# Graph edge convolution with batch norm, per-node maximum, residual and layer norm

A Trainium2 kernel in raw Bass, and a series of changes to it. Each change is traced through the code, then its result is given.

The kernel folds batch-norm statistics into the edge network's weights and writes per-node tables to DRAM. It then steps through the edge list in two halves at once. Pool gathers source rows by indirect DMA into `xs` and later `xb`, PE transposes and multiplies them, ACT applies the ReLU and builds one-hot selectors, and DVE keeps running maxima and normalises finished node groups. SP streams the keys, table windows and outputs. If `in_order` is not set, every engine takes an `Else` branch, and there the edges are handled tile by tile. All ordering between engines is by explicit semaphores with counted waits.

## The inputs

The reference program's inputs, by name, type and shape:

~~~text
x: float32 [6250, 64]
src: int32 [200000]
dst: int32 [200000]
L0_gnn_gamma: float32 [64]
L0_gnn_beta: float32 [64]
L0_gnn_W1: float32 [128, 128]
L0_gnn_b1: float32 [128]
L0_gnn_W2: float32 [128, 64]
L0_gnn_b2: float32 [64]
~~~

## The kernel

This version passes the check below. Parts that the changes do not touch are left out, as marked.

~~~python
import concourse.bass as bass
import concourse.mybir as mybir
import numpy as np
from contextlib import ExitStack
def edge_conv_program(nc, x, src, dst, gamma, beta, W1, b1, W2, b2, out):
    f32, i32, bf16 = mybir.dt.float32, mybir.dt.int32, mybir.dt.bfloat16
    ALU, ACT, AX = mybir.AluOpType, mybir.ActivationFunctionType, mybir.AxisListType
    P = 128
    N, C = x.shape
    E = src.shape[0]
    HID = W1.shape[1]
    C1 = C + 1
    TG = 4
    GE = TG * P
    WI = 2
    WE = WI * GE
    SL = 42
    NPC = 3
    SR = SL * NPC
    WB = 7
    NI = -(-E // (2 * WE)) * WI
    NW = -(-(NI // WI) // WB) * WB
    NI = NW * WI
    S = NW * WE
    BASE = (0, E - S)
    TILES = S // P
    SB = 112
    NB = TILES // SB
    PN, TN = P, -(-N // P)
    LR = N - (PN - 1) * TN
    XG = -(-TN // TG)
    TH = -(-TN // 2)
    AG = -(-TH // TG)
    AU = 2 * AG - (TN % 2 if TH % TG == 1 else 0)
    AS = 4
    NOH = 14
    AHEAD = 5
    PICKED = 28
    REST = 8
    NX = 12
    NXB = 8
    NS = 4
    LB = NW - WB
    GROUPS = [(w, w + WB) for w in range(0, LB, WB)] + [(LB, NW - 2), (NW - 2, NW - 1), (NW - 1, NW)]
    ROWS = 64 + SL
    SCALE = -(2.0 ** 112)
    EPS = 1e-5
    FAR = 1.0e6
    GT = -(-E // P)
    ND = 6
    assert C == 64 and HID == P and S <= E < 2 * S and TILES == NB * SB and 0 < LR < TN and PN * TN <= N + SL and TN == 2 * TH - 1 and NW <= P
    assert E - S >= 1 and 2 * S - E >= GE and SB % TG == 0
    total = PICKED * TN
    picked, fill, tiles = [], [], 0
    for k in range(NI):
        if tiles == (len(picked) + 1) * TN:
            picked.append(k + 1)
        want = total * max(k - 1, 0) // (NI - REST) - tiles
        fill.append(max(0, min(want, 9, (len(picked) + 1) * TN - tiles, total - tiles)))
        tiles += fill[k]
    ahead = [min(total, max(sum(fill[0:k + 1]) + AHEAD if k else 0, min(k, 2) * NOH // 2)) for k in range(NI + 1)]
    gathered = [k for k in range(NI) if k not in picked]
    ends = {w1 * WI + 2: (n, w0 % WB, w0 % WB + w1 - w0) for n, (w0, w1) in enumerate(GROUPS)}
    LAST = NI - 3
    first_step = [0] + [k + 1 for k in picked]
    assert len(picked) == PICKED and tiles == total and picked[-1] < LAST and GROUPS[-3][1] * WI + 2 == NI - 2
    assert all(ahead[k] - NOH <= sum(fill[0:k]) for k in range(NI + 1)) and all(fill[k] == 0 for k in range(2))
    def wide_rows(k):
        return k in gathered and gathered.index(k) >= NX
    def wide_slot(i):
        return (i + NX // 2) % NXB
    taken = [k for k in range(NI) if not wide_rows(k)]
    def sides(k):
        return 1 if k == 0 else 2
    def landed(g):
        return 16 * TG * sides(gathered[g])
    def wide_landed(i):
        return 16 * TG * 2 * (i // NXB + 1)
    keys_dram = nc.dram_tensor("keys_dram", [NW, 2 * WE], bf16, kind="Internal").ap()
    reset_dram = nc.dram_tensor("reset_dram", [NW, 2 * WE], bf16, kind="Internal").ap()
    a_dram = nc.dram_tensor("a_dram", [N + SL, NPC, HID], bf16, kind="Internal").ap()
    b_dram = nc.dram_tensor("b_dram", [P * TN, HID], f32, kind="Internal").ap()
    xp_dram = nc.dram_tensor("xp_dram", [N + SL, C], f32, kind="Internal").ap()
    ctx = ExitStack()
    with ctx:
        def sb(name, shape, dt=f32):
            return ctx.enter_context(nc.sbuf_tensor(name, shape, dt))
        def pb(name, shape, dt=f32):
            return ctx.enter_context(nc.psum_tensor(name, shape, dt))
        def sem(name):
            return ctx.enter_context(nc.semaphore(name))
# ... lines 92 to 138 left out
        kb = sb("kb", [P, NS, 2 * WE], bf16)
        rb = sb("rb", [P, NS, WE], bf16)
        aw = sb("aw", [SR, NS, 2, HID], bf16)
        hid = sb("hid", [HID, 2, 2, GE])
        runmax = sb("runmax", [P, 2, GE])
        xwin = sb("xwin", [ROWS, WB, C])
        bias2 = sb("bias2", [ROWS, WB, C])
        y = sb("y", [ROWS, WB, C])
        norm = sb("norm", [ROWS, 5, WB])
        best = sb("best", [P, 1 + N])
        pair_ix = sb("pair_ix", [P, 2], i32)
        dst_row = sb("dst_row", [1, P], i32)
        col_row = sb("col_row", [1, P], i32)
        msg = sb("msg", [C1, P])
        acc = sb("acc", [P, C1])
        xblk = sb("xblk", [P, C])
        cen_sq = sb("cen_sq", [P, C])
        nrm = sb("nrm", [P, 5])
        yblk = sb("yblk", [P, C])
        spacer = sb("spacer", [P, 1])
        src_tv = src_t[:, :].rearrange("p (h b e) -> p h b e", h=2, b=NB)
        src_b = src_t[0:PN, 0:2 * GE]
        xn = late[:, :].rearrange("p (t c) -> p t c", c=C)
        xn_v = late[:, :].rearrange("p (q a) -> p q a", q=TH)
        xf = late[0:C, 0:2 * P]
        node_key = best[0:PN, 0:GE].bitcast(bf16)
        xg = best[:, GE:3 * GE].rearrange("p (u e) -> p u e", u=2)
        onehot = best[0:SR, 3 * GE:5 * GE].bitcast(bf16).rearrange("p (u h e) -> p u h e", u=2, h=2)
        pick = best[:, 5 * GE:5 * GE + 2 * TG * 2 * SL].rearrange("p (u n s) -> p u n s", u=2, s=SL)
        xp = best[:, 7 * GE:9 * GE].rearrange("p (h e) -> p h e", h=2)
        a_st = oh[:, :, :].rearrange("p n e -> p (n e)")[:, 0:2 * AS * TG * NPC * HID]\
            .rearrange("p (s t h w c) -> p s t h w c", s=AS, t=TG, h=2, w=NPC)
        rows = best[:, 10 * GE:10 * GE + 2 * TG * 2 * C1].rearrange("p (u n c) -> p u n c", u=2, c=C1)
        xs = xb[:, :, :, :, :].rearrange("p u t h c -> p (u t h c)").rearrange("p (u t h c) -> p u t h c", t=TG, h=2, c=C)
        a_slots = oh[:, :, :].rearrange("p n e -> p (n e)").bitcast(f32)[:, 0:AS * TG * NPC * HID]\
            .rearrange("p (s e) -> p s e", s=AS)
        b_st = [xb[:, NX // 2 + g, :, :, :] for g in range(2)] + \
            [a_slots[:, g, 0:TG * 2 * HID].rearrange("p (t h c) -> p t h c", t=TG, h=2) for g in (3, 0, 1, 2)] + [xb[:, NX // 2, :, :, :]]
        pair = xs[:, 0, 0, :, :]
        down = best[0:NW, 7 * GE:7 * GE + WE + 1].bitcast(bf16).rearrange("p (h e) -> p h e", h=2)
        a_rows = a_st[:, :, :, :, :, :].rearrange("p s t h w c -> p s (t h) (w c)")
        keys = hid[0:NW, 0, :, :].rearrange("p h e -> p (h e)").bitcast(bf16).rearrange("p (h e) -> p h e", h=2)
        reset = hid[0:NW, 1, :, :].rearrange("p h e -> p (h e)").bitcast(bf16).rearrange("p (h e) -> p h e", h=2)
        step = step_t[0:NW, :, :]
        sums = step_t[:, :, :].rearrange("p h e -> p (h e)")[0:ROWS, 0:WB * C].rearrange("p (w c) -> p w c", c=C)
        res, cen = part[:, :], part_sq[:, :]
        xt = best[:, 0:TH * PN]
        xt_v = xt.rearrange("p (q e) -> p q e", e=PN)
        fold = best[:, TH * PN:TH * PN + P]
        stat = best[:, TH * PN + P:TH * PN + P + 16]
        squares = kb[:, :, :].rearrange("p s e -> p (s e)").bitcast(f32)[:, 0:TH * PN]
        src_f = rb[:, :, :].rearrange("p s e -> p (s e)").bitcast(f32)[0:SB, 0:2 * NB * P]\
            .rearrange("p (h b e) -> p h b e", h=2, b=NB)
        last_r = best[0:NW, 8 * GE:8 * GE + 2 * WE].rearrange("p (h e) -> p h e", h=2)
        ps_x = pb("ps_x", [P, GE])
        ps_h = pb("ps_h", [HID, 2, GE])
        ps_mr = pb("ps_mr", [P, GE])
        ps_acc = pb("ps_acc", [P, GE])
        ps_g = pb("ps_g", [P, 2, GE])
        ps_k = pb("ps_k", [P, GE])
        acc_v = ps_acc[0:ROWS, 0:WB * C1].rearrange("p (w c) -> p w c", c=C1)
        slots_ps = ps_acc[:, GE - SL:GE]
# ... lines 201 to 212 left out
        X_PARTS = [(0, 3 * TG), (3 * TG, TH)]
        SRC_GROUPS = [(1, 3), (3, 5), (5, NB)]
        LAST_GROUPS = [(i, h) for i in range(WI) for h in range(2)]
# ... lines 216 to 225 left out
        part_ready, sum_ps, mean_ready, sq_ready, var_ps = sem("part_ready"), sem("sum_ps"), sem("mean_ready"), sem("sq_ready"), sem("var_ps")
        std_in, std_ready, fold_ready, bias_ps, weights_ready = sem("std_in"), sem("std_ready"), sem("fold_ready"), sem("bias_ps"), sem("weights_ready")
        keys_ready, reset_ready, step_ready = sem("keys_ready"), sem("reset_ready"), sem("step_ready")
        last_r_ready, last_ps, last_ready = sem("last_r_ready"), sem("last_ps"), sem("last_ready")
        order_ready, order_ps, flag_ready = sem("order_ready"), sem("order_ps"), sem("flag_ready")
        slot_ps, slot_key_ready = sem("slot_ps"), sem("slot_key_ready")
        firsts_ready, tail_ps, tail_ready = sem("firsts_ready"), sem("tail_ps"), sem("tail_ready")
        a_ps, a_hi, a_rest, a_mid, a_lo = sem("a_ps"), sem("a_hi"), sem("a_rest"), sem("a_mid"), sem("a_lo")
        a_out = [sem(f"a_out{s}") for s in range(AS)]
        b_ps, b_even, b_odd, b_first, b_out = sem("b_ps"), sem("b_even"), sem("b_odd"), sem("b_first"), sem("b_out")
        keys_out, xp_out = sem("keys_out"), sem("xp_out")
        dve_step = sem("dve_step")
        rows_in = [sem(f"rows_in{u}") for u in range(NX)]
        wide_in = [sem(f"wide_in{u}") for u in range(NXB)]
        wide_ps = sem("wide_ps")
        key_in = [sem(f"key_in{s}") for s in range(NS)]
        rst_in = [sem(f"rst_in{s}") for s in range(NS)]
        aw_in = [sem(f"aw_in{s}") for s in range(NS)]
        xwin_in = sem("xwin_in")
        src_b_in, node_key_ready, node_ps = sem("src_b_in"), sem("node_key_ready"), sem("node_ps")
        oh_ready, segment_ps = sem("oh_ready"), sem("segment_ps")
        distance, onehot_ready, pick_ready = sem("distance"), sem("onehot_ready"), sem("pick_ready")
        x_ps, x_sb = sem("x_ps"), sem("x_sb")
        hid_ps, hid_sb = sem("hid_ps"), sem("hid_sb")
        msg_ps, turn_ps, run_ready = sem("msg_ps"), sem("turn_ps"), sem("run_ready")
        rows_sb = sem("rows_sb")
        acc_ps, added = sem("acc_ps"), sem("added")
        end_step, end_sq, end_std, xwin_used = sem("end_step"), sem("end_sq"), sem("end_std"), sem("xwin_used")
        y_ready, y_out, tail_out = sem("y_ready"), sem("y_out"), sem("tail_out")
        spaced = sem("spaced")
        g_in, g_pair_in, g_x_ps, g_x_sb = sem("g_in"), sem("g_pair_in"), sem("g_x_ps"), sem("g_x_sb")
        g_hid_ps, g_hid_sb, g_msg_ps, g_msg = sem("g_hid_ps"), sem("g_hid_sb"), sem("g_msg_ps"), sem("g_msg")
        g_col, g_merged, g_block, g_acc_ps, g_acc_sb = sem("g_col"), sem("g_merged"), sem("g_block"), sem("g_acc_ps"), sem("g_acc_sb")
        g_step, g_sq, g_std, g_x_in, g_y, g_out = sem("g_step"), sem("g_sq"), sem("g_std"), sem("g_x_in"), sem("g_y"), sem("g_out")
        block = ctx.enter_context(nc.Block())
        def overlapped(ap, start, rows_, width, stride):
            return bass.AP(tensor=ap.tensor, offset=start, ap=[[stride, rows_], [1, width]])
        def unit_tiles(u):
            return min(TG, (TN + 1 - u % 2) // 2 - u // 2 * TG)
        def node_blocks(eng, body):
            with eng.Fori(0, N // P) as b:
                body(b, b * P)
            if N % P:
                body(N // P, N - P)
        def edge_tiles(eng, body):
            with eng.Fori(0, E // P) as i:
                body(i, i * P)
            if E % P:
                body(E // P, E - P)
        @block.sync
        def _(sp):
# ... lines 277 to 298 left out
            def load_src(m):
                if m > 0:
                    sp.wait_ge(node_key_ready, m)
                for h in range(2):
                    e0 = BASE[h] + picked[m] * GE
                    sp.dma_start(src_b[:, h * GE:(h + 1) * GE],
                                 src[e0:e0 + GE].rearrange("(a e) -> a e", a=1).to_broadcast([PN, GE])).then_inc(src_b_in, 16)
# ... lines 306 to 314 left out
            def load_keys(w):
                s = w % NS
                sp.dma_start(kb[0:SR, s, :], keys_dram[w:w + 1, :].to_broadcast([SR, 2 * WE])).then_inc(key_in[s], 16)
            def load_resets(w):
                s = w % NS
                pair = bass.AP(tensor=reset_dram.tensor, offset=w * 2 * WE, ap=[[WE, 2], [0, C], [1, WE]])
                sp.dma_start(rb[:, s, :], pair).then_inc(rst_in[s], 16)
            table = a_dram[0:PN * TN, :, :].rearrange("(p t) w c -> p t (w c)", t=TN)
            for g in range(AG):
                t0, t1 = 2 * g * TG, min(TN, 2 * g * TG + 2 * TG)
                sp.wait_ge(a_lo, min(2 * g + 2, AU))
                for p0, p1 in ((0, 112), (112, PN)):
                    sp.dma_start(table[p0:p1, t0:t1, :], a_rows[p0:p1, g % AS, 0:t1 - t0, :])\
# ... lines 328 to 335 left out
            for g in range(AG):
                t0, t1 = 2 * g * TG, min(TN, 2 * g * TG + 2 * TG)
                sp.wait_ge(b_even, g + 1)
                sp.wait_ge(b_odd, min(g + 1, AU - AG))
                for p0, p1 in ((0, 112), (112, PN)):
                    sp.dma_start(b_table[p0:p1, t0:t1, :], b_st[g][p0:p1, :, :, :].rearrange("p t h c -> p (t h) c")[:, 0:t1 - t0, :])\
                        .then_inc(b_first if g == 0 else b_out, 16)
            sp.wait_ge(flag_ready, 1)
            windowed = sp.value_load(in_order[0:1, 0:1], min_val=0, max_val=1)
            def starts(ap, last):
                _, firsts = nc.values_load_multi_w_load_instructions(
                    ap, engines=[mybir.EngineType.SP], min_val=0, max_val=last,
                    skip_runtime_bounds_check_because="in_order is set only where every start lies in 0..last")
                return firsts
            def load_table(w):
                s = w % NS
                firsts = starts(first_a[0:1, :, w], N)
                for h in range(2):
                    sp.dma_start(aw[:, s, h, :], a_dram[bass.ds(firsts[h], SL), :, :].rearrange("n w c -> (n w) c")).then_inc(aw_in[s], 16)
            def load_window(w):
                load_keys(w)
                load_table(w)
                load_resets(w)
            def load_nodes(b):
                if b > 0:
                    sp.wait_ge(xwin_used, b)
                for h in range(2):
                    firsts = starts(first_o[0:1, h, b * WB:(b + 1) * WB], N)
                    for p in range(WB):
                        sp.dma_start(xwin[h * 64:h * 64 + SL, p, :], xp_dram[bass.ds(firsts[p], SL), :]).then_inc(xwin_in, 16)
# ... lines 366 to 373 left out
            with sp.If(windowed == 1):
                sp.wait_ge(weights_ready, 2)
                for s in range(AS):
                    sp.wait_ge(a_out[s], 32 * len(range(s, AG, AS)))
                load_table(0)
                for w in range(1, NS):
# ... lines 380 to 388 left out
                for w in range(NW):
                    sp.wait_ge(run_ready, (w + 1) * WI)
                    if w + NS < NW:
                        load_window(w + NS)
                    if segment < PICKED and (w + 1) * WI > first_step[segment - 1] - 5:
                        load_src(segment)
                        segment += 1
                    if w >= WB and w % WB == 1:
                        load_nodes(w // WB)
                    if w >= WB and w % WB == 2:
                        store_nodes(w // WB - 1)
                sp.wait_ge(y_out, 32 * LB)
                sp.wait_ge(tail_out, 16 * WB)
            with sp.Else():
# ... lines 403 to 407 left out
                for s in range(AS):
                    sp.wait_ge(a_out[s], 32 * len(range(s, AG, AS)))
                def node_block(b, first):
                    sp.wait_ge(g_step, b * 6 + 2)
                    sp.dma_start(xblk[:, :], x[bass.ds(first, P), :]).then_inc(g_x_in, 16)
                    sp.wait_ge(g_y, b + 1)
                    sp.dma_start(out[bass.ds(first, P), :], yblk[:, :]).then_inc(g_out, 16)
                node_blocks(sp, node_block)
                sp.wait_ge(g_out, 16 + 16 * -(-N // P))
        @block.gpsimd
        def _(pool):
            pool.memset(ident[:, :], 0.0).then_inc(consts_ready, 1)
            pool.wait_ge(consts_ready, 1)
            pool.affine_select(out=ident[:, :], in_=ident[:, :], compare_op=ALU.not_equal, fill=1.0, base=0,
                               pattern=[[-1, P]], channel_multiplier=1).then_inc(consts_ready, 1)
            pool.iota(slot_row[:, :], pattern=[[1, SL]], base=1, channel_multiplier=0,
                      allow_small_or_imprecise_dtypes=True).then_inc(consts_ready, 1)
            pool.iota(slot_rep[:, :], pattern=[[1, SL], [0, NPC]], base=1, channel_multiplier=0,
                      allow_small_or_imprecise_dtypes=True).then_inc(consts_ready, 1)
            pool.iota(part_col[:, :], pattern=[[0, 1]], base=0, channel_multiplier=1,
                      allow_small_or_imprecise_dtypes=True).then_inc(consts_ready, 1)
            handshakes = [0]
            def space():
                pool.memset(spacer[:, :], 0.0).then_inc(spaced, 1)
                handshakes[0] += 1
                pool.wait_ge(spaced, handshakes[0])
            def gather(g):
                k = gathered[g]
                b, q = divmod(k * TG, SB)
                for t in range(TG):
                    for h in range(sides(k)):
                        pool.indirect_dma_start(xs[:, g, t, h, :], None, x[:, :],
                                                bass.IndirectOffsetOnAxis(ap=src_ix[:, b, q + t, h:h + 1], axis=0))\
                            .then_inc(rows_in[g], 16)
                        space()
            def gather_wide(i):
                k = gathered[NX + i]
                u = wide_slot(i)
                if i == 0:
                    pool.wait_ge(b_first, 32)
                    pool.wait_ge(b_out, 32 * (AG - 1))
                if i >= NXB:
                    pool.wait_ge(wide_ps, i - NXB + 1)
                elif i >= NXB - NX // 2:
                    pool.wait_ge(x_ps, 2 * u + 2)
                b, q = divmod(k * TG, SB)
                for t in range(TG):
                    for h in range(2):
                        pool.indirect_dma_start(xb[:, u, t, h, :], None, b_dram[:, :],
                                                bass.IndirectOffsetOnAxis(ap=src_ix[:, b, q + t, h:h + 1], axis=0))\
                            .then_inc(wide_in[u], 16)
                        space()
            pool.wait_ge(src_ix_ready, 2)
            for g in range(NX):
                gather(g)
            pool.wait_ge(flag_ready, 1)
            windowed = pool.value_load(in_order[0:1, 0:1], min_val=0, max_val=1)
            with pool.If(windowed == 1):
                pool.wait_ge(src_ix_ready, 5)
                for i in range(len(gathered) - NX):
                    gather_wide(i)
                def scatter(p):
                    pool.indirect_dma_start(out[:, :], bass.IndirectOffsetOnAxis(ap=tail_ix[0:ROWS, p:p + 1], axis=0),
                                            y[:, p, :], None, bounds_check=N - 1, oob_is_err=False).then_inc(tail_out, 16)
                pool.wait_ge(tail_ready, 1)
                pool.wait_ge(y_ready, LB // WB + 1)
                pool.wait_ge(y_out, 32 * LB)
                for p in range(WB - 2):
                    scatter(p)
                for p in range(WB - 2, WB):
                    pool.wait_ge(y_ready, len(GROUPS) - WB + p + 1)
                    scatter(p)
            with pool.Else():
                for u in range(NX):
                    pool.wait_ge(rows_in[u], landed(u))
                def edge_tile(i, first):
                    loaded = pool.to_reg(i * 48 + 48)
# ... lines 485 to 491 left out
        def _(act):
# ... lines 493 to 518 left out
            def x_hi_piece(g):
                t0, t1 = g * TG, min(TN, g * TG + TG)
                act.activation(xtab[0:PN, t0:t1, 0, :], xn[0:PN, t0:t1, :], ACT.Copy).then_inc(x_hi, 1)
# ... lines 522 to 526 left out
            def split_hi(u):
                n = unit_tiles(u)
                act.wait_ge(a_ps, u // 2 + 1)
                if u >= 2 * AS and u % 2 == 0:
                    act.wait_ge(a_out[u // 2 % AS], 32 * (u // (2 * AS)))
                act.activation(a_st[0:PN, u // 2 % AS, 0:n, u % 2, 0, :],
                               ps_a[u % 4][0:PN, 0:n * HID].rearrange("p (t c) -> p t c", c=HID), ACT.Copy).then_inc(a_hi, 1)
            def split_mid(u):
                n = unit_tiles(u)
                act.wait_ge(a_rest, u + 1)
                act.activation(a_st[0:PN, u // 2 % AS, 0:n, u % 2, 1, :],
                               ps_a[u % 4][0:PN, 0:n * HID].rearrange("p (t c) -> p t c", c=HID), ACT.Copy).then_inc(a_mid, 1)
            act.wait_ge(step_ready, 1)
            act.activation(down[:, :, :], step[:, :, :], ACT.Relu, scale=-1.0, accum_out=order_col[:, :]).then_inc(order_ready, 1)
            split_hi(0)
            for u in range(AU):
# ... lines 543 to 545 left out
            for g in range(AG):
                n = min(TG, TH - g * TG)
                act.wait_ge(b_ps, g + 1)
                if g >= 2:
                    act.wait_ge(a_out[(AG + g - 2) % AS], 32 * len(range((AG + g - 2) % AS, AG, AS)))
                if g == AG - 1:
                    act.wait_ge(b_first, 32)
# ... lines 553 to 555 left out
            def last_piece(n, i, h):
                act.wait_ge(last_ps, n + 1)
                act.activation(last_v[:, :, :, i, h], last_keys_ps.rearrange("p (t w) -> p t w", w=NW), ACT.Copy).then_inc(last_ready, 1)
            def node_keys(m):
                act.wait_ge(src_b_in, 32 * m + 32)
                if m > 0:
                    act.wait_ge(node_ps, m)
                act.activation(node_key, src_b, ACT.Identity, bias=node0[0:PN, :]).then_inc(node_key_ready, 1)
            def window_onehot(k):
                w, i = divmod(k, WI)
                s = w % NS
                if i == 0:
                    act.wait_ge(key_in[s], 16 * (w // NS + 1))
                act.activation(onehot[:, k % 2, :, :],
                               kb[0:SR, s, :].rearrange("p (h e) -> p h e", h=2)[:, :, i * GE:(i + 1) * GE],
                               ACT.Abs, bias=minus_key[0:SR, :]).then_inc(distance, 1)
                act.wait_ge(distance, k + 1)
                act.activation(onehot[:, k % 2, :, :], onehot[:, k % 2, :, :], ACT.Relu, bias=ones[0:SR, 0:1],
                               scale=-1.0).then_inc(onehot_ready, 1)
# ... lines 575 to 579 left out
            for g in range(4, XG):
                x_hi_piece(g)
            act.wait_ge(weights_ready, 2)
            act.wait_ge(flag_ready, 1)
            windowed = act.value_load(in_order[0:1, 0:1], min_val=0, max_val=1)
            with act.If(windowed == 1):
                def x_mid_piece(g):
                    t0, t1 = g * TG, min(TN, g * TG + TG)
                    act.wait_ge(x_rest, g + 1)
                    act.activation(xtab[0:PN, t0:t1, 1, :], xn[0:PN, t0:t1, :], ACT.Copy).then_inc(x_mid, 1)
                def norm_square(n, c0, c1):
                    act.wait_ge(end_step, n * ND + 4)
                    if n > 0:
                        act.wait_ge(y_out, 32 * WB * min(n, LB // WB))
                    act.activation(y[:, c0:c1, :], bias2[:, c0:c1, :], ACT.Square).then_inc(end_sq, 1)
                def norm_std(n, c0, c1):
                    act.wait_ge(end_step, n * ND + 5)
                    act.activation(norm[:, 3, c0:c1], norm[:, 2, c0:c1], ACT.Sqrt, bias=eps_col[0:ROWS, :], scale=1.0 / C).then_inc(end_std, 1)
                def take_x(k):
                    act.wait_ge(x_ps, gathered.index(k) + 1)
                    act.activation(xg[:, k % 2, :], ps_x[:, :], ACT.Copy).then_inc(x_sb, 1)
                def take_picked(k):
                    act.wait_ge(segment_ps, picked.index(k) + 1)
                    act.activation(xp, ps_g[:, :, :], ACT.Copy).then_inc(x_sb, 1)
                def take_rows(j):
                    act.wait_ge(turn_ps, j + 1)
                    act.activation(rows[:, j % 2, :, 0:C], ps_mr[:, :].rearrange("p (t c) -> p t c", c=C),
                                   ACT.Copy).then_inc(rows_sb, 1)
                def hidden(k):
                    act.wait_ge(hid_ps, k + 1)
                    act.activation(hid[:, k % 2, :, :], ps_h[:, :, :], ACT.Relu, bias=bias1[:, :]).then_inc(hid_sb, 1)
                take_x(0)
                segment = 1
                for k in range(NI - 1):
                    if k + 1 in picked:
                        take_picked(k + 1)
                    if 1 <= k <= 2:
                        last_piece(2 * k - 1, *LAST_GROUPS[2 * k - 1])
                    if k >= 2:
                        take_rows(k - 2)
                    if k + 1 in gathered and not wide_rows(k + 1):
                        take_x(k + 1)
                    hidden(k)
                    if k <= 1:
                        last_piece(2 * k, *LAST_GROUPS[2 * k])
                    if k == 0:
                        window_onehot(1)
                    if k + 2 < NI:
                        window_onehot(k + 2)
                    for g in range(2 * k, min(2 * k + 2, XG)):
                        x_mid_piece(g)
                    if segment < PICKED and k == first_step[segment - 1] + 1:
                        node_keys(segment)
                        segment += 1
                    if k in ends:
                        norm_square(*ends[k])
                        if k == NI - 2:
                            norm_std(*ends[k])
                    if k - 1 in ends:
                        norm_std(*ends[k - 1])
                take_rows(NI - 3)
                take_rows(NI - 2)
                hidden(NI - 1)
                norm_square(*ends[NI])
                norm_std(*ends[NI])
                take_rows(NI - 1)
                norm_square(*ends[NI + 2])
                norm_std(*ends[NI + 2])
            with act.Else():
                def edge_tile(i, first):
                    act.wait_ge(g_merged, i * P + 1)
                    act.dma_start(pair_ix[:, 0:1], src[bass.ds(first, P)].rearrange("(p a) -> p a", a=1)).then_inc(g_in, 16)
                    act.dma_start(pair_ix[:, 1:2], dst[bass.ds(first, P)].rearrange("(p a) -> p a", a=1)).then_inc(g_in, 16)
# ... lines 653 to 658 left out
                def node_block(b, first):
# ... lines 660 to 662 left out
                    act.wait_ge(g_step, b * 6 + 11)
                    act.activation(cen_sq[:, :], cen[:, :], ACT.Square, accum_out=nrm[:, 2:3]).then_inc(g_sq, 1)
                    act.wait_ge(g_sq, b + 1)
                    act.activation(nrm[:, 3:4], nrm[:, 2:3], ACT.Sqrt, bias=eps_col[:, :], scale=1.0 / C).then_inc(g_std, 1)
                node_blocks(act, node_block)
        @block.vector
        def _(dve):
            done = [0]
            def chain(ins):
                done[0] += 1
                ins.then_inc(dve_step, 1)
                dve.wait_ge(dve_step, done[0])
# ... lines 675 to 720 left out
            for h in range(2):
                dve.tensor_scalar(keys[:, h, :], dst_r[:, h, 1:WE + 1], win_key[:, h:h + 1], None, ALU.subtract).then_inc(keys_ready, 1)
            dve.tensor_tensor(step[:, :, :], dst_r[:, :, 1:WE + 2], dst_r[:, :, 0:WE + 1], ALU.subtract).then_inc(step_ready, 1)
            dve.wait_ge(var_ps, 1)
            dve.tensor_scalar(bn[:, 1:2], ps_var, 1.0 / N, EPS, ALU.mult, ALU.add).then_inc(std_in, 1)
# ... lines 726 to 730 left out
            dve.tensor_tensor(bn[:, 5:6], bet[:, :], bn[:, 3:4], ALU.subtract).then_inc(fold_ready, 1)
            dve.tensor_scalar(w_xs[:, :], w_b[:, :], bn[:, 4:5], None, ALU.mult).then_inc(weights_ready, 1)
            def split_rest(u):
                n = unit_tiles(u)
                bank = ps_a[u % 4][0:PN, 0:n * HID].rearrange("p (t c) -> p t c", c=HID)
                dve.wait_ge(a_hi, u + 1)
                dve.tensor_tensor(bank, bank, a_st[0:PN, u // 2 % AS, 0:n, u % 2, 0, :], ALU.subtract).then_inc(a_rest, 1)
            def split_lo(u):
                n = unit_tiles(u)
                bank = ps_a[u % 4][0:PN, 0:n * HID].rearrange("p (t c) -> p t c", c=HID)
                dve.wait_ge(a_mid, u + 1)
                dve.tensor_tensor(a_st[0:PN, u // 2 % AS, 0:n, u % 2, 2, :], bank, a_st[0:PN, u // 2 % AS, 0:n, u % 2, 1, :],
                                  ALU.subtract).then_inc(a_lo, 1)
            def take_src(n):
                b0, b1 = SRC_GROUPS[n]
                dve.wait_ge(src_ps, n + 2)
                dve.tensor_copy(src_ix[:, b0:b1, :, :],
                                ps_src[(n + 1) % 2][:, 0:(b1 - b0) * 2 * SB].rearrange("p (b h q) -> p b q h", h=2, q=SB))\
                    .then_inc(src_ix_ready, 1)
            dve.wait_ge(step_ready, 1)
            dve.tensor_scalar(reset[:, :, :], step[:, :, 0:WE], SCALE, None, ALU.mult).then_inc(reset_ready, 1)
            split_rest(0)
            for u in range(AU):
# ... lines 754 to 761 left out
            for g in range(AU - AG):
                dve.wait_ge(b_ps, g + 1)
                if g >= 2:
                    dve.wait_ge(a_out[(AG + g - 2) % AS], 32 * len(range((AG + g - 2) % AS, AG, AS)))
                dve.tensor_copy(b_st[g][0:PN, 0:TG, 1, :], ps_a[(2 * (AG + g) + 1) % 4][0:PN, :].rearrange("p (t c) -> p t c", c=HID))\
                    .then_inc(b_odd, 1)
            dve.wait_ge(bias_ps, 1)
            dve.tensor_tensor(bias1[:, :], ps_bias, b1c[:, :], ALU.add).then_inc(weights_ready, 1)
            dve.wait_ge(win_in, 32)
            chain(dve.memset(first_a[:, 0, 0:1], 0))
# ... lines 772 to 785 left out
            chain(dve.tensor_reduce(order[:, 6:7], order[:, 1:6], AX.X, ALU.min))
            dve.tensor_scalar(in_order[:, :], order[:, 6:7], 0.0, None, ALU.is_ge).then_inc(flag_ready, 1)
            chain(dve.memset(ps_acc[:, 0:GE - SL], 0.0))
            chain(dve.tensor_copy(slots_ps, slot_row[:, :]))
# ... lines 790 to 796 left out
            for h in range(2):
                chain(dve.tensor_scalar(last_r[:, h, :], dst_r[:, h, 1:WE + 1], win_pick[:, h:h + 1], None, ALU.subtract))
                dve.scalar_tensor_tensor(last_r[:, h, :], step[:, h, 1:WE + 1], 0.0, last_r[:, h, :], ALU.is_gt, ALU.mult).then_inc(last_r_ready, 1)
            dve.wait_ge(keys_out, 48)
            for s in range(AS):
                dve.wait_ge(a_out[s], 32 * len(range(s, AG, AS)))
            dve.wait_ge(flag_ready, 1)
            windowed = dve.value_load(in_order[0:1, 0:1], min_val=0, max_val=1)
            with dve.If(windowed == 1):
                def take_nodes(m):
                    dve.wait_ge(node_key_ready, m + 1)
                    if m > 0:
                        dve.wait_ge(oh_ready, m * TN)
                    dve.tensor_copy(ps_k[0:PN, :], node_key.bitcast(f32)).then_inc(node_ps, 1)
                    dve.wait_ge(node_ps, m + 1)
                def x_rest_piece(g):
                    t0, t1 = g * TG, min(TN, g * TG + TG)
                    dve.wait_ge(x_hi, g + 1)
                    dve.tensor_tensor(xn[0:PN, t0:t1, :], xn[0:PN, t0:t1, :], xtab[0:PN, t0:t1, 0, :], ALU.subtract).then_inc(x_rest, 1)
                def x_lo_piece(g):
                    t0, t1 = g * TG, min(TN, g * TG + TG)
                    dve.wait_ge(x_mid, g + 1)
                    dve.tensor_tensor(xtab[0:PN, t0:t1, 2, :], xn[0:PN, t0:t1, :], xtab[0:PN, t0:t1, 1, :], ALU.subtract).then_inc(x_lo, 1)
                def node_onehot(n):
                    if n % TN == 0:
                        take_nodes(n // TN)
                    dve.tensor_scalar(oh[0:PN, n % NOH, :], node_keys_ps, n % TN + 0.5, None, ALU.is_equal).then_inc(oh_ready, 1)
# ... lines 824 to 845 left out
                def norm_var(n, c0, c1):
                    dve.wait_ge(end_sq, n + 1)
                    dve.tensor_reduce(norm[:, 2, c0:c1], y[:, c0:c1, :], AX.X, ALU.add).then_inc(end_step, 1)
# ... lines 849 to 857 left out
                for k in range(NI + 3):
# ... lines 859 to 866 left out
                    if 2 <= k <= NI + 1:
                        if k == 2:
                            dve.wait_ge(last_ready, len(LAST_GROUPS))
                            chain(dve.memset(rows[:, :, :, C:C1], 1.0))
                        dve.tensor_tensor(pick[:, k % 2, :, :], slots_v,
# ... lines 872 to 907 left out
            with dve.Else():
                dve.wait_ge(node_key_ready, 1)
                dve.wait_ge(last_r_ready, 2)
                dve.memset(best[0:C, :], SCALE).then_inc(g_msg, 1)
                dve.memset(best[C:C1, :], 0.0).then_inc(g_msg, 1)
# ... lines 913 to 926 left out
                def node_block(b, first):
# ... lines 928 to 933 left out
                    dve.wait_ge(g_step, n0 + 1)
                    dve.scalar_tensor_tensor(res[:, :], res[:, :], 0.0, xblk[:, :], ALU.max, ALU.add).then_inc(g_step, 1)
                    dve.wait_ge(g_step, n0 + 2)
                    dve.tensor_reduce(nrm[:, 0:1], res[:, :], AX.X, ALU.add).then_inc(g_step, 1)
# ... lines 938 to 944 left out
                    dve.wait_ge(g_step, n0 + 6)
                    dve.tensor_scalar(yblk[:, :], cen[:, :], nrm[:, 4:5], None, ALU.mult).then_inc(g_y, 1)
                node_blocks(dve, node_block)
        @block.tensor
        def _(pe):
# ... lines 950 to 971 left out
            def transpose_src(n):
                b0, b1 = SRC_GROUPS[n]
                for b in range(b0, b1):
                    for h in range(2):
                        c0 = ((b - b0) * 2 + h) * SB
                        last = pe.transpose(ps_src[(n + 1) % 2][:, c0:c0 + SB], src_f[:, h, b, :], ident[0:SB, 0:SB])
                last.then_inc(src_ps, 1)
            def table_tiles(g):
                q0, q1 = g * TG, min(TH, g * TG + TG)
                if g >= 2:
                    pe.wait_ge(a_lo, 2 * g - 2)
                for q in range(q0, q1):
                    for h in range(min(2, TN - 2 * q)):
# ... lines 985 to 1004 left out
            for g in range(AG):
                q0, q1 = g * TG, min(TH, g * TG + TG)
                if g == 0:
                    pe.wait_ge(weights_ready, 1)
                if g < 2:
                    pe.wait_ge(a_lo, min(2 * (AG + g - 1), AU))
                else:
                    pe.wait_ge(b_even, g - 1)
                    pe.wait_ge(b_odd, g - 1)
                for q in range(q0, q1):
                    for h in range(min(2, TN - 2 * q)):
# ... lines 1016 to 1021 left out
            pe.wait_ge(b_even, AG)
            pe.wait_ge(b_odd, AU - AG)
            pe.matmul(ps_tail[0:64, :], ones[0:1, 0:64], first_f[:, 0, LB:NW + 1], start=True, stop=True)
            pe.matmul(ps_tail[64:ROWS, :], ones[0:1, 0:SL], first_f[:, 1, LB:NW + 1], start=True, stop=True).then_inc(tail_ps, 1)
            pe.wait_ge(weights_ready, 2)
            pe.wait_ge(tail_ready, 1)
            pe.wait_ge(ones_ready, 3)
            pe.wait_ge(flag_ready, 1)
            windowed = pe.value_load(in_order[0:1, 0:1], min_val=0, max_val=1)
            with pe.If(windowed == 1):
# ... lines 1032 to 1038 left out
                def narrow(n):
                    for h in range(2):
                        pe.matmul(ps_g[h * C:(h + 1) * C, h, :], xtab[0:PN, n % TN, 2, :],
                                  oh[0:PN, n % NOH, h * GE:(h + 1) * GE], start=False, stop=False)
# ... lines 1043 to 1054 left out
                def last_piece(m, i, h):
                    pe.wait_ge(last_r_ready, h + 1)
                    if m >= 1:
                        pe.wait_ge(last_ready, m)
                    for t in range(TG):
                        e0 = (i * TG + t) * P
                        last = pe.transpose(last_keys_ps[:, t * NW:(t + 1) * NW], last_r[:, h, e0:e0 + P], ident[0:NW, 0:NW])
                    last.then_inc(last_ps, 1)
                def rows_across(k):
                    g = gathered.index(k)
                    pe.wait_ge(rows_in[g], landed(g))
                    for t in range(TG):
                        last = pe.transpose(ps_x[:, t * P:(t + 1) * P], xs[:, g, t, :, :].rearrange("p h c -> p (h c)"), ident[:, :])
                    last.then_inc(x_ps, 1)
                pe.wait_ge(zeros_ready, 4)
                rows_across(0)
                def messages(j):
                    for h in range(2):
                        last = pe.matmul(ps_mr[h * C:(h + 1) * C, :], w2[:, :], hid[:, j % 2, h, :], start=True, stop=True)
                    last.then_inc(msg_ps, 1)
                def turn(j):
                    pe.wait_ge(run_ready, j + 1)
                    for t in range(TG):
                        last = pe.transpose(ps_mr[:, t * P:(t + 1) * P], runmax[:, j % 2, t * P:(t + 1) * P], ident[:, :])
                    last.then_inc(turn_ps, 1)
                def rows_wide(k):
                    i = gathered.index(k) - NX
                    u = wide_slot(i)
                    pe.wait_ge(wide_in[u], wide_landed(i))
                    for h in range(2):
                        for t in range(TG):
# ... lines 1086 to 1123 left out
                def older(k):
                    if k >= 2:
                        pe.wait_ge(rows_sb, k - 1)
                    messages(k - 1)
                    if k >= 2:
                        sums_of(k - 2)
# ... lines 1130 to 1169 left out
            with pe.Else():
                def edge_tile(i, first):
                    gathered = pe.to_reg(i * 32 + 32)
                    pe.wait_ge(consts_ready, 4)
                    pe.wait_ge(g_pair_in, gathered)
                    for side in range(2):
                        last = pe.transpose(ps_x[0:C, side * P:(side + 1) * P], pair[:, side, :], ident[:, :])
# ... lines 1177 to 1183 left out
                def node_block(b, first):
                    pe.wait_ge(g_acc_sb, b + 1)
                    pe.wait_ge(g_block, b + 1)
                    pe.transpose(ps_acc[:, 0:C1], msg[:, :], ident[0:C1, 0:C1]).then_inc(g_acc_ps, 1)
                node_blocks(pe, node_block)
_INS = ["x", "src", "dst", "L0_gnn_gamma", "L0_gnn_beta", "L0_gnn_W1", "L0_gnn_b1", "L0_gnn_W2", "L0_gnn_b2"]
def kernel(**inputs):
# ... lines 1191 to 1194 left out
    for name in _INS:
        a = np.ascontiguousarray(inputs[name])
        arrays[f"in_{name}"] = a
        args.append(nc.dram_tensor(f"in_{name}", a.shape, mybir.dt.from_np(a.dtype), kind="ExternalInput").ap())
    out = nc.dram_tensor("out_0", inputs["x"].shape, mybir.dt.float32, kind="ExternalOutput").ap()
# ... lines 1200 to 1203 left out
~~~

## The check

Each version is built for the chip and then run in the instruction-level simulator with its race detector on. The run must end, and the outputs must be finite and agree with the reference within bounds. A version can fail by a data race (a PSUM bank conflict among them), a semaphore race, a deadlock, NaN or inf, wrong values, a read of memory that it has not written, or a refusal by the build. The simulator fills memory that was never written with NaN and refuses most reads of bytes that still belong to an earlier tile.

## Change 1, to the kernel above

~~~diff
--- before.py
+++ after.py
@@ -155,7 +155,6 @@
         cen_sq = sb("cen_sq", [P, C])
         nrm = sb("nrm", [P, 5])
         yblk = sb("yblk", [P, C])
-        spacer = sb("spacer", [P, 1])
         src_tv = src_t[:, :].rearrange("p (h b e) -> p h b e", h=2, b=NB)
         src_b = src_t[0:PN, 0:2 * GE]
         xn = late[:, :].rearrange("p (t c) -> p t c", c=C)
@@ -426,20 +425,19 @@
                       allow_small_or_imprecise_dtypes=True).then_inc(consts_ready, 1)
             pool.iota(part_col[:, :], pattern=[[0, 1]], base=0, channel_multiplier=1,
                       allow_small_or_imprecise_dtypes=True).then_inc(consts_ready, 1)
-            handshakes = [0]
-            def space():
-                pool.memset(spacer[:, :], 0.0).then_inc(spaced, 1)
-                handshakes[0] += 1
-                pool.wait_ge(spaced, handshakes[0])
             def gather(g):
                 k = gathered[g]
                 b, q = divmod(k * TG, SB)
                 for t in range(TG):
                     for h in range(sides(k)):
+                        n = t * sides(k) + h
+                        if n >= 2:
+                            pool.wait_ge(rows_in[g], 16 * (n - 1))
+                        elif g > 0:
+                            pool.wait_ge(rows_in[g - 1], landed(g - 1) - 16 * (1 - n))
                         pool.indirect_dma_start(xs[:, g, t, h, :], None, x[:, :],
                                                 bass.IndirectOffsetOnAxis(ap=src_ix[:, b, q + t, h:h + 1], axis=0))\
                             .then_inc(rows_in[g], 16)
-                        space()
             def gather_wide(i):
                 k = gathered[NX + i]
                 u = wide_slot(i)
@@ -453,10 +451,14 @@
                 b, q = divmod(k * TG, SB)
                 for t in range(TG):
                     for h in range(2):
+                        n = t * 2 + h
+                        if n >= 2:
+                            pool.wait_ge(wide_in[u], wide_landed(i) - landed(1) + 16 * (n - 1))
+                        elif i > 0:
+                            pool.wait_ge(wide_in[wide_slot(i - 1)], wide_landed(i - 1) - 16 * (1 - n))
                         pool.indirect_dma_start(xb[:, u, t, h, :], None, b_dram[:, :],
                                                 bass.IndirectOffsetOnAxis(ap=src_ix[:, b, q + t, h:h + 1], axis=0))\
                             .then_inc(wide_in[u], 16)
-                        space()
             pool.wait_ge(src_ix_ready, 2)
             for g in range(NX):
                 gather(g)
~~~

The change deletes `spacer` and `space()` and paces the gathers in `gather` and `gather_wide` by waiting on the `rows_in` or `wide_in` count left by the gather two places earlier. Two things are to be checked: whether every awaited `rows_in` and `wide_in` count is reached by gathers already issued, and whether every reader of `xs` and `xb` waits for a full count rather than a partial one.

`picked` holds only values `k + 1`, so `gathered[0]` is step 0, `sides(0)` is 1, and slot 0 gets four gathers of 16 on `rows_in[0]`. When gather `n` is about to be issued, `16 * n` has been issued and the wait asks for `16 * (n - 1)`. The waits on slot `g - 1` ask for at most `landed(g - 1)`. The `wide_in` waits follow the same pattern on top of the `128 * (i // NXB)` of earlier rounds. Every count is reached.

Which gather reaches it is not fixed. Gathers 0 and 1 of slot 0 are issued with no wait, and at `n` = 2 Pool waits for `rows_in[0]` at 16 with both outstanding. The Trainium skill, "DMA: Bandwidth & Descriptors", states that two DMAs in flight on one semaphore can fill each other's count. Either gather can bring it to 16, which is a semaphore race. `gather_wide` repeats this on `wide_in[6]`, but the `gather` loop comes first.

The readers wait for full counts: `rows_across` for `landed(g)`, `rows_wide` for `wide_landed(i)`. On a chip the early pass would only loosen the pacing; the check still refuses it.

Verdict: it fails with a semaphore race.

Result: the version failed with a semaphore race.

~~~text
SemaphoreRace: Pool (I-4938) waits for semaphore $166 rows_in0 >= 16, which can be met by Pool (I-4932) (incremented it to 16) and also by Pool (I-4935) (incremented it to 32): on hardware the wait may pass after either.
~~~

## Change 2, to the kernel above

~~~diff
--- before.py
+++ after.py
@@ -39,6 +39,7 @@
     REST = 8
     NX = 12
     NXB = 8
+    LEAD = (10.5, 5.0)
     NS = 4
     LB = NW - WB
     GROUPS = [(w, w + WB) for w in range(0, LB, WB)] + [(LB, NW - 2), (NW - 2, NW - 1), (NW - 1, NW)]
@@ -155,7 +156,6 @@
         cen_sq = sb("cen_sq", [P, C])
         nrm = sb("nrm", [P, 5])
         yblk = sb("yblk", [P, C])
-        spacer = sb("spacer", [P, 1])
         src_tv = src_t[:, :].rearrange("p (h b e) -> p h b e", h=2, b=NB)
         src_b = src_t[0:PN, 0:2 * GE]
         xn = late[:, :].rearrange("p (t c) -> p t c", c=C)
@@ -252,7 +252,6 @@
         acc_ps, added = sem("acc_ps"), sem("added")
         end_step, end_sq, end_std, xwin_used = sem("end_step"), sem("end_sq"), sem("end_std"), sem("xwin_used")
         y_ready, y_out, tail_out = sem("y_ready"), sem("y_out"), sem("tail_out")
-        spaced = sem("spaced")
         g_in, g_pair_in, g_x_ps, g_x_sb = sem("g_in"), sem("g_pair_in"), sem("g_x_ps"), sem("g_x_sb")
         g_hid_ps, g_hid_sb, g_msg_ps, g_msg = sem("g_hid_ps"), sem("g_hid_sb"), sem("g_msg_ps"), sem("g_msg")
         g_col, g_merged, g_block, g_acc_ps, g_acc_sb = sem("g_col"), sem("g_merged"), sem("g_block"), sem("g_acc_ps"), sem("g_acc_sb")
@@ -426,11 +425,6 @@
                       allow_small_or_imprecise_dtypes=True).then_inc(consts_ready, 1)
             pool.iota(part_col[:, :], pattern=[[0, 1]], base=0, channel_multiplier=1,
                       allow_small_or_imprecise_dtypes=True).then_inc(consts_ready, 1)
-            handshakes = [0]
-            def space():
-                pool.memset(spacer[:, :], 0.0).then_inc(spaced, 1)
-                handshakes[0] += 1
-                pool.wait_ge(spaced, handshakes[0])
             def gather(g):
                 k = gathered[g]
                 b, q = divmod(k * TG, SB)
@@ -439,7 +433,6 @@
                         pool.indirect_dma_start(xs[:, g, t, h, :], None, x[:, :],
                                                 bass.IndirectOffsetOnAxis(ap=src_ix[:, b, q + t, h:h + 1], axis=0))\
                             .then_inc(rows_in[g], 16)
-                        space()
             def gather_wide(i):
                 k = gathered[NX + i]
                 u = wide_slot(i)
@@ -456,7 +449,6 @@
                         pool.indirect_dma_start(xb[:, u, t, h, :], None, b_dram[:, :],
                                                 bass.IndirectOffsetOnAxis(ap=src_ix[:, b, q + t, h:h + 1], axis=0))\
                             .then_inc(wide_in[u], 16)
-                        space()
             pool.wait_ge(src_ix_ready, 2)
             for g in range(NX):
                 gather(g)
@@ -624,17 +616,15 @@
                         last_piece(2 * k, *LAST_GROUPS[2 * k])
                     if k == 0:
                         window_onehot(1)
-                    if k + 2 < NI:
+                    if k + 2 <= LAST:
                         window_onehot(k + 2)
                     for g in range(2 * k, min(2 * k + 2, XG)):
                         x_mid_piece(g)
                     if segment < PICKED and k == first_step[segment - 1] + 1:
                         node_keys(segment)
                         segment += 1
-                    if k in ends:
+                    if k in ends and k < NI - 2:
                         norm_square(*ends[k])
-                        if k == NI - 2:
-                            norm_std(*ends[k])
                     if k - 1 in ends:
                         norm_std(*ends[k - 1])
                 take_rows(NI - 3)
~~~

The change removes `spacer`, `spaced` and `space()`, adds an unused `LEAD`, stops `window_onehot` at step `LAST`, and skips the in-loop `norm_square` and `norm_std` at `NI - 2`. Two things are to be checked: whether every `onehot` half and `onehot_ready` count that another engine needs is still produced, and whether every group in `ends` still gets the `end_sq` and `end_std` increments that its consumers await.

`window_onehot` raises `distance` and `onehot_ready`. Ending at `LAST` = `NI - 3` drops the calls for steps `NI - 2` and `NI - 1`, so both totals fall by two. The only printed wait on either is the one on `distance` inside the function; the readers of `onehot` stand in lines left out, so this place cannot be settled here.

The keys of `ends` are `w1 * WI + 2`. Group `(LB, NW - 2)`, index q = `LB // WB`, has key `NI - 2`; the last two groups have `NI` and `NI + 2`. ACT's loop stops at `k` = `NI - 2`, where `k < NI - 2` now excludes that key, and `k - 1` never gets there. After the loop only groups q + 1 and q + 2 are squared. DVE's `norm_var(q)` waits for `end_sq` at q + 1 while it stands at q.

The next increment is `norm_square(q + 1)`, behind `take_rows(NI - 2)` and its `turn_ps` wait. Passing that would not help: the square waits for `end_step` at `(q + 1) * 6 + 4`, which counts `norm_var(q)`'s own step, `q * 6 + 5`. ACT waits for DVE and DVE for ACT. The lost `norm_std(q)` is a second fault, met later because it follows `norm_var(q)`.

Verdict: it deadlocks.

Result: the version deadlocked.

~~~text
DeadlockException: Deadlock detected!
simulate(): machine quiescent with 46 timeline(s) still parked — deadlock:
  core 0 I-11054: parked on SemWait { wait: SyncWait { sync_type: semaphore, id: 213, ant_name: Some("turn_ps"), wait_mode: sem_ge_imm, wait_value: Some(195), wait_reg: None }, receive_overhead_ns: 8 }
  core 0 I-11056: parked on DeviceAcquire { device: Engine { engine: Activation, component: WAIT_STAGE }, role: OTHER, parts: DeviceParts { mask: 65535, mode: 0 } }
  core 0 I-11058: parked on DeviceAcquire { device: Engine { engine: Activation, component: WAIT_STAGE }, role: OTHER, parts: DeviceParts { mask: 65535, mode: 0 } }
  core 0 I-14018: parked on SemWait { wait: SyncWait { sync_type: semaphore, id: 219, ant_name: Some("end_sq"), wait_mode: sem_ge_imm, wait_value: Some(14), wait_reg: None }, receive_overhead_ns: 7 }
[cut]
~~~

## Change 3, to the kernel above

~~~diff
--- before.py
+++ after.py
@@ -453,10 +453,14 @@
                 b, q = divmod(k * TG, SB)
                 for t in range(TG):
                     for h in range(2):
+                        n = t * 2 + h
+                        if n >= 2:
+                            pool.wait_ge(wide_in[u], wide_landed(i) - landed(1) + 16 * (n - 1))
+                        elif i > 0:
+                            pool.wait_ge(wide_in[wide_slot(i - 1)], wide_landed(i - 1) - 16 * (1 - n))
                         pool.indirect_dma_start(xb[:, u, t, h, :], None, b_dram[:, :],
                                                 bass.IndirectOffsetOnAxis(ap=src_ix[:, b, q + t, h:h + 1], axis=0))\
                             .then_inc(wide_in[u], 16)
-                        space()
             pool.wait_ge(src_ix_ready, 2)
             for g in range(NX):
                 gather(g)
~~~

The change replaces `space()` in `gather_wide` with waits on the `wide_in` count left by the gather two places earlier, and leaves `gather` as it was. Two things are to be checked: whether `wide_landed(i) - landed(1) + 16 * (n - 1)` and the counts for slot `wide_slot(i - 1)` are reached by gathers already issued, and whether `xb` is read only after the full `wide_landed(i)`.

Each round of `gather_wide` issues eight gathers of 16 on `wide_in[u]`. `landed(1)` is 128 and `wide_landed(i)` is 128 times `i // NXB + 1`, so the base of a round is `128 * (i // NXB)`. Before gather `n`, base plus `16 * n` has been issued and base plus `16 * (n - 1)` is awaited. For slot `wide_slot(i - 1)` all eight are issued, and the wait asks for the full count or 16 less. All counts are reached.

In round 0 the slot is (0 + 6) % 8 = 6. Neither branch applies to gathers 0 and 1, since `i` is 0, so both go out with no wait between them. At `n` = 2 Pool waits for `wide_in[6]` at 16. The Trainium skill's "DMA: Bandwidth & Descriptors" says a DMA's engines finish independently and that two DMAs sharing a semaphore mix their counts. Either one can satisfy the wait: a semaphore race.

PE's `rows_wide` waits for `wide_landed(i)`, the full sum, before it reads `xb`. A chip would therefore compute correct data; the ambiguous pacing wait breaks the check's rule alone.

Verdict: it fails with a semaphore race.

Result: the version failed with a semaphore race.

~~~text
SemaphoreRace: Pool (I-5413) waits for semaphore $184 wide_in6 >= 16, which can be met by Pool (I-5407) (incremented it to 16) and also by Pool (I-5410) (incremented it to 32): on hardware the wait may pass after either.
~~~

## Change 4, to the kernel above

~~~diff
--- before.py
+++ after.py
@@ -252,7 +252,6 @@
         acc_ps, added = sem("acc_ps"), sem("added")
         end_step, end_sq, end_std, xwin_used = sem("end_step"), sem("end_sq"), sem("end_std"), sem("xwin_used")
         y_ready, y_out, tail_out = sem("y_ready"), sem("y_out"), sem("tail_out")
-        spaced = sem("spaced")
         g_in, g_pair_in, g_x_ps, g_x_sb = sem("g_in"), sem("g_pair_in"), sem("g_x_ps"), sem("g_x_sb")
         g_hid_ps, g_hid_sb, g_msg_ps, g_msg = sem("g_hid_ps"), sem("g_hid_sb"), sem("g_msg_ps"), sem("g_msg")
         g_col, g_merged, g_block, g_acc_ps, g_acc_sb = sem("g_col"), sem("g_merged"), sem("g_block"), sem("g_acc_ps"), sem("g_acc_sb")
@@ -426,11 +425,6 @@
                       allow_small_or_imprecise_dtypes=True).then_inc(consts_ready, 1)
             pool.iota(part_col[:, :], pattern=[[0, 1]], base=0, channel_multiplier=1,
                       allow_small_or_imprecise_dtypes=True).then_inc(consts_ready, 1)
-            handshakes = [0]
-            def space():
-                pool.memset(spacer[:, :], 0.0).then_inc(spaced, 1)
-                handshakes[0] += 1
-                pool.wait_ge(spaced, handshakes[0])
             def gather(g):
                 k = gathered[g]
                 b, q = divmod(k * TG, SB)
@@ -439,7 +433,6 @@
                         pool.indirect_dma_start(xs[:, g, t, h, :], None, x[:, :],
                                                 bass.IndirectOffsetOnAxis(ap=src_ix[:, b, q + t, h:h + 1], axis=0))\
                             .then_inc(rows_in[g], 16)
-                        space()
             def gather_wide(i):
                 k = gathered[NX + i]
                 u = wide_slot(i)
@@ -456,7 +449,6 @@
                         pool.indirect_dma_start(xb[:, u, t, h, :], None, b_dram[:, :],
                                                 bass.IndirectOffsetOnAxis(ap=src_ix[:, b, q + t, h:h + 1], axis=0))\
                             .then_inc(wide_in[u], 16)
-                        space()
             pool.wait_ge(src_ix_ready, 2)
             for g in range(NX):
                 gather(g)
~~~

The change removes the semaphore `spaced` and the function `space()`, so the indirect gathers are issued with no memset and wait between them, and `spacer` stays allocated but unused. Two things are to be checked: whether the remaining waits on `b_first`, `b_out`, `wide_ps` and `x_ps` protect every `xb` slot that `gather_wide` overwrites, and whether readers await full `rows_in` and `wide_in` counts with several gathers in flight.

`spaced` was raised only by the memset of `spacer`, never by a gather, so the deleted wait ordered no gathered data. Rounds 0 and 1 of `gather_wide` use slots 6 and 7, rounds 2 to 7 slots 0 to 5. Slots 6 and 7 served `b_st`; round 0 waits for `b_first` at 32 and `b_out` at `32 * (AG - 1)`, two stores of 16 per stage, which also completes `b_dram`. An `xs` slot is half an `xb` slot, so slot `u` overlays `xs` slots `2u` and `2u + 1`, and `x_ps` at `2 * u + 2` covers both of their transposes. From round 8, `wide_ps` at `i - NXB + 1` covers the round that held the slot before. Every reuse stays ordered.

Only `gather(g)` raises `rows_in[g]`: four gathers for slot 0, eight for the others, so `landed(g)` is their whole sum, 64 or 128. PE's `rows_across` and Pool's fallback both wait for it. `rows_wide` waits for `wide_landed(i)`, 128 per round, and the next round in that slot cannot start earlier than its `wide_ps` wait. A complete sum holds whatever order the gathers finish in.

Verdict: it passes the check.

Result: the version passed the check.

## Change 5, to the kernel above

~~~diff
--- before.py
+++ after.py
@@ -439,7 +439,6 @@
                         pool.indirect_dma_start(xs[:, g, t, h, :], None, x[:, :],
                                                 bass.IndirectOffsetOnAxis(ap=src_ix[:, b, q + t, h:h + 1], axis=0))\
                             .then_inc(rows_in[g], 16)
-                        space()
             def gather_wide(i):
                 k = gathered[NX + i]
                 u = wide_slot(i)
@@ -456,7 +455,6 @@
                         pool.indirect_dma_start(xb[:, u, t, h, :], None, b_dram[:, :],
                                                 bass.IndirectOffsetOnAxis(ap=src_ix[:, b, q + t, h:h + 1], axis=0))\
                             .then_inc(wide_in[u], 16)
-                        space()
             pool.wait_ge(src_ix_ready, 2)
             for g in range(NX):
                 gather(g)
~~~

The change drops the two calls of `space()` in `gather` and `gather_wide` and leaves its definition, `spaced` and `spacer` in place without a user. Two things are to be checked: whether back-to-back gathers sharing one `rows_in` or `wide_in` semaphore are awaited only by full counts, and whether the waits left in `gather_wide` order each reuse of an `xb` slot after its last reader.

`rows_in` has one semaphore per slot, `NX` = 12 in all, and `gather(g)` alone increments `rows_in[g]`. Slot 0 receives 4 times 16 = 64, every other slot 8 times 16 = 128, and these are the values of `landed(g)` for which `rows_across` and Pool's fallback loop wait. `wide_in[u]` receives 128 in each round, and `rows_wide` waits for the matching `wide_landed(i)`. The Trainium skill, "DMA: Bandwidth & Descriptors", lets one conclude that data has landed only from the full increment; here the full total of all sharers is awaited, so gathers may overlap and finish in any order.

`space()` waited for its memset, not for a DMA, so slot reuse never rested on it. The waits left are at the head of every round but round 1, which follows round 0's. Round 0 takes slot 6 after `b_first` at 32 and `b_out` at `32 * (AG - 1)`, when all `b_st` stores have landed. Rounds 2 to 7 wait for `x_ps` at `2 * u + 2`, past the transposes of the two `xs` slots under slot `u`. Round 8 and later wait for `wide_ps` at `i - NXB + 1`, past the same slot's previous round. The unused definitions issue nothing.

Verdict: it passes the check.

Result: the version passed the check.
